# Top-k attention joined with a six-layer local transformer over 2048 tokens

A Trainium2 kernel in raw Bass, and a series of changes to it. Each change is traced through the code, then its result is given.

`front` normalises the input and projects q, k and v; `topk_attention` then handles 32 heads in overlapping periods, and each period works on several neighbouring heads at once. PE computes scores into PSUM, ACT evacuates them to `S`, counts signs against trial thresholds and takes exponentials into `E`, and DVE refines the thresholds, masks `E` and scales the context. Unit flags send doubtful rows to `repair`, after which the local transformer runs and `join` adds the two branches. Within a block, the order between engines and between dependent steps on DVE is kept by explicit semaphore counts; in `topk_attention`, `Steps` keeps DVE's counts from a base per head.

## The inputs

The reference program's inputs, by name, type and shape:

~~~text
L0_attn_x: float32 [2, 1024, 128]
L0_attn_qkv_w: float32 [384, 128]
L0_attn_qkv_b: float32 [384]
L0_attn_out_w: float32 [128, 128]
L0_attn_out_b: float32 [128]
L0_ffn_Wqkv: float32 [6, 128, 3072]
L0_ffn_q_scale: float32 [6, 64]
L0_ffn_k_scale: float32 [6, 64]
L0_ffn_Wo: float32 [6, 1024, 128]
L0_ffn_ln_g: float32 [6, 128]
L0_ffn_ln_b: float32 [6, 128]
L0_ffn_W1: float32 [6, 128, 682]
L0_ffn_b1: float32 [6, 682]
L0_ffn_W2: float32 [6, 341, 128]
L0_ffn_b2: float32 [6, 128]
~~~

## The kernel

This version passes the check below. Parts that the changes do not touch are left out, as marked.

~~~python
from contextlib import ExitStack
import concourse.bass as bass
from concourse import mybir
F32 = mybir.dt.float32
BF16 = mybir.dt.bfloat16
I32 = mybir.dt.int32
ALU = mybir.AluOpType
ACT = mybir.ActivationFunctionType
AX = mybir.AxisListType
ds = bass.ds
SKIP_A = False
FORCE = []
SKIP_B = False
P = 128
BANK = 512
EPS = 1e-5
B, T = 2, 1024
TOK = B * T
TILES = TOK // P
HEADS, HD = 16, 8
K_TOP = int(0.7 * T)
FILL = -10000.0
GROUPS = B * HEADS
QT = T // P
HALF = QT // 2
KBLK = T // P
UNITS = GROUPS * QT
SC = 2.0 ** -40
EXP_SCALE = HD ** -0.5 / SC
Z = -0.5221
DENSITY = 0.3481
WINDOW = 8
SQRT_BITS = float(0x1fbd1df5)
NEXT_UP = 2.0 ** -24 * 1.0001
class Steps:
    def __init__(self, eng, sem, base=0):
        self.eng, self.sem, self.base, self.n = eng, sem, base, 0
# ... lines 38 to 40 left out
    def wait(self):
        self.eng.wait_ge(self.sem, self.base + self.n)
def front(nc, ctx, A, M):
    sb = lambda n, s, d=F32: ctx.enter_context(nc.sbuf_tensor(n, s, d))
    sem = lambda n: ctx.enter_context(nc.semaphore(n))
    ps = M["ps"]
    with ExitStack() as own:
        osb = lambda n, s, d=F32: own.enter_context(nc.sbuf_tensor(n, s, d))
# ... lines 49 to 71 left out
        G = TOK // BANK
# ... lines 73 to 76 left out
            def _(sp):
                loads = [(x0, A["x_t"]), (w, A["a_w"]), (bq, A["a_bq"]), (bk, A["a_bk"]), (bv, A["a_bv"]),
                         (M["hmask"], A["c_hmask"]), (M["ident"], A["c_ident"]), (M["iota8"], A["c_iota8"])]
                for t, a in loads:
                    sp.dma_start(t[:], a).then_inc(s_ld, 16)
                for name in ("pt_out", "pv_done", "ctx_out"):
                    sp.sem_inc(M[name], 2)
                sp.wait_ge(s_ld, 16 * len(loads))
                sp.nop().then_inc(s_end, 1)
            @block.vector
            def _(dve):
                nc.vector.memset(M["mean_w"][:], 1.0 / P).then_inc(s_set, 1)
                nc.vector.memset(M["eps"][:], EPS).then_inc(s_set, 1)
                nc.vector.memset(M["xa"][:], 0.0).then_inc(s_set, 1)
                nc.vector.memset(M["vh"][:], 1.0).then_inc(s_set, 1)
                nc.vector.memset(M["flags"][:], 0.0).then_inc(s_set, 1)
                dve.wait_ge(s_end, 1)
                nc.vector.tensor_scalar(bqs[:], bq[:], SC, None, ALU.mult).then_inc(s_set, 1)
                for g in range(G):
                    dve.wait_ge(s_mean, g + 1)
                    nc.vector.tensor_tensor(col(xc, g), col(x0, g), bank(g), ALU.subtract).then_inc(s_xc, 1)
                for g in range(G):
                    dve.wait_ge(s_sd, g + 1)
                    nc.vector.reciprocal(col(sq, g), col(sq, g)).then_inc(s_rs, 1)
                    dve.wait_ge(s_rs, g + 1)
                    nc.vector.tensor_tensor(col(xn, g), col(xc, g), col(sq, g), ALU.mult).then_inc(s_xn, 1)
                for g in range(G):
                    dve.wait_ge(s_v, 4 * g + 4)
                    nc.vector.tensor_tensor(
                        M["v"][:, 4 * g:4 * g + 4, :], bank(g).rearrange("p (t f) -> p t f", t=4),
                        bv[:].unsqueeze(1).to_broadcast([P, 4, P]), ALU.add).then_inc(s_ve, 1)
            @block.tensor
            def _(pe):
                pe.wait_ge(s_end, 1)
                pe.wait_ge(s_set, 1)
                for g in range(G):
                    nc.tensor.matmul(bank(g), M["mean_w"][:], col(x0, g), start=True, stop=True).then_inc(s_mean, 1)
                for g in range(G):
                    pe.wait_ge(s_sq, g + 1)
                    nc.tensor.matmul(bank(4 + g), M["mean_w"][:], col(sq, g), start=True, stop=True).then_inc(s_var, 1)
                for g in range(G):
                    pe.wait_ge(s_xn, g + 1)
                    nc.tensor.matmul(bank(g), w[:, 0:P], col(xn, g), start=True, stop=True).then_inc(s_qk, 1)
                    nc.tensor.matmul(bank(4 + g), w[:, P:2 * P], col(xn, g), start=True, stop=True).then_inc(s_qk, 1)
                for t in range(TILES):
                    if t % 4 == 0:
                        pe.wait_ge(s_qke, 2 * (t // 4) + 2)
                    nc.tensor.matmul(ps[:, P * t:P * (t + 1)], xn[:, P * t:P * (t + 1)], w[:, 2 * P:3 * P],
                                     start=True, stop=True).then_inc(s_v, 1)
            @block.scalar
            def _(act):
                act.wait_ge(s_set, 6)
                for g in range(G):
                    act.wait_ge(s_xc, g + 1)
                    nc.scalar.activation(col(sq, g), col(xc, g), ACT.Square).then_inc(s_sq, 1)
                for g in range(G):
                    act.wait_ge(s_var, g + 1)
                    nc.scalar.activation(col(sq, g), bank(4 + g), ACT.Sqrt, bias=M["eps"][:]).then_inc(s_sd, 1)
                for g in range(G):
                    act.wait_ge(s_qk, 2 * g + 2)
                    nc.scalar.activation(col(M["q_t"], g), bank(g), ACT.Identity, bias=bqs[:], scale=SC).then_inc(s_qke, 1)
                    nc.scalar.activation(col(M["k_t"], g), bank(4 + g), ACT.Identity, bias=bk[:]).then_inc(s_qke, 1)
            @block.gpsimd
            def _(pool):
                for g in range(G):
                    pool.wait_ge(s_xn, g + 1)
                    if g == 0:
                        pool.wait_ge(s_set, 3)
                    b, at = g * BANK // T, g * BANK % T
                    nc.gpsimd.tensor_copy(M["xa"][:, b, 1 + at:1 + at + BANK], col(xn, g))
def topk_attention(nc, ctx, M):
    ps = M["ps"]
    sem = lambda n: ctx.enter_context(nc.semaphore(n))
# ... lines 150 to 161 left out
    s_pt = sem("probs_t_ready")
    s_h = sem("dve_head_steps")
    s_t = sem("dve_tail_steps")
    s_c = sem("dve_context_steps")
    s_pe, s_pv, s_cx = (M[n] for n in ("pt_out", "pv_done", "ctx_out"))
    with ExitStack() as own:
        sb = lambda n, s, d=F32: own.enter_context(nc.sbuf_tensor(n, s, d))
        S = sb("scores", [P, 2, QT, T])
        E = sb("exps", [P, QT, T])
        U = sb("signed", [P, 4, T])
        Y = sb("pushed", [P, 2, T])
        PT = sb("probs_t", [P, 2, KBLK, P])
        junk_a = sb("junk_act", [P, QT, T], BF16)
        junk_d = U[:].bitcast(BF16).rearrange("p a (b t) -> p (a b) t", b=2)
        qm = sb("q_masked", [P, 2, T])
        st = lambda n: sb(n, [P, 2, QT])
        tot, cnt, mx, nb = (st(n) for n in ("row_sum", "count", "row_max", "exp_bias"))
        pt = sb("points", [P, 2, 4, 2, QT])
        step, diff, diff2 = (sb(n, [P, 2, QT]) for n in ("step", "diff", "diff_far"))
        sig, tmp = sb("sigma", [P, QT]), sb("tmp", [P, QT])
        cross = sb("crossed", [P, 2, QT], I32)
        side, sgn, x, nud, idx, idx2 = (st(n) for n in ("side", "sgn", "signed_thr", "nudged", "idx", "idx_next"))
        thr, num, kth, nxt, bad, tmp2 = (st(n) for n in ("thr", "exact_num", "kth", "next_value", "bad", "off"))
        bn = sb("bn", [P, 2, QT, 6])
        top8 = sb("top8", [P, QT, 8])
        hit = sb("hit", [P, QT, 8])
        pick = sb("pick", [P, QT, 8])
        rden = sb("rden", [P, QT])
        def within(n):
            return not isinstance(n, int) or 0 <= n < GROUPS
        def scores(pe, n, g, tiles):
            b = n // HEADS
            pe.wait_ge(s_qm, n + 1)
            for j in tiles:
                if not (isinstance(n, int) and 8 * n + j < 2):
                    pe.wait_ge(s_ev, QT * n + j - 1)
                for h in range(2):
                    mm = nc.tensor.matmul(ps[:, BANK * (2 * (j % 2) + h):BANK * (2 * (j % 2) + h + 1)],
                                          qm[:, g, P * j:P * (j + 1)],
                                          M["k_t"][:, ds(b * T + BANK * h, BANK)], start=True, stop=True)
                mm.then_inc(s_sc, 1)
        def probs_t(pe, n, j):
            pe.wait_ge(s_p, QT * n + j + 1)
            for h in range(2):
                pe.wait_ge(s_pe, 2 * QT * n + 2 * j + h + 1)
                for c in range(4):
                    mm = nc.tensor.transpose(ps[:, BANK * (4 + h) + P * c:BANK * (4 + h) + P * (c + 1)],
                                             E[:, j, P * (4 * h + c):P * (4 * h + c + 1)], M["ident"][:])
                mm.then_inc(s_pt, 1)
        def pv(pe, n, g, j):
            if j == 0:
                pe.wait_ge(s_vh, n + 1)
            if j == 0:
                pe.wait_ge(s_cx, n + 2)
            pe.wait_ge(s_pe, 2 * QT * n + 2 * j + 4)
            o = BANK * (6 + j // HALF) + 16 * (j % HALF)
            for c in range(KBLK):
                mm = nc.tensor.matmul(ps[:, o:o + HD + 1], PT[:, j % 2, c, :], M["vh"][:, g, c, :],
                                      start=(c == 0), stop=(c == KBLK - 1))
            mm.then_inc(s_pv, 1)
        def turn_ahead(pe, n, g, tiles):
            for j in tiles:
                if j < QT:
                    probs_t(pe, n, j)
                if j > 0:
                    pv(pe, n, g, j - 1)
        AHEAD = 2
        def pe_period(pe, n, g):
            if within(n + 2):
                scores(pe, n + 2, g, range(0, 2))
            if within(n - 1):
                turn_ahead(pe, n - 1, 1 - g, range(AHEAD, QT + 1))
            for j, last in ((0, 5), (1, QT)):
                if within(n + 2):
                    scores(pe, n + 2, g, range(2 + 3 * j, last))
                if within(n):
                    turn_ahead(pe, n, g, (j,))
        def evacuate(act, n, g, tiles):
            for j in tiles:
                if not (isinstance(n, int) and n < 2):
                    act.wait_ge(s_p, QT * n - 2 * QT + j + 1)
                act.wait_ge(s_sc, QT * n + j + 1)
                nc.scalar.activation(S[:, g, j, :], ps[:, 2 * BANK * (j % 2):2 * BANK * (j % 2 + 1)], ACT.Identity,
                                     accum_out=tot[:, g, j:j + 1]).then_inc(s_ev, 1)
        def count(act, n, g, k, tiles):
            if tiles[0] == 0:
                act.wait_ge(s_nt, 4 * n + k + 1)
                if not (isinstance(n, int) and n + k == 0):
                    act.wait_ge(s_ct, 3 * n + k)
            for j in tiles:
                ins = nc.scalar.activation(junk_a[:, j, :], S[:, g, j, :], ACT.Sign, bias=pt[:, g, k, 0, j:j + 1],
                                           accum_out=cnt[:, g, j:j + 1])
            if tiles[-1] == QT - 1:
                ins.then_inc(s_ct, 1)
        def exps(act, n, g, j):
            act.wait_ge(s_mx, n + 1)
            nc.scalar.activation(E[:, j, :], S[:, g, j, :], ACT.Exp, bias=nb[:, g, j:j + 1],
                                 scale=EXP_SCALE).then_inc(s_ex, 1)
        def evacuate_t(act, n, j):
            act.wait_ge(s_pv, QT * n + j + 1)
            for h in range(2):
                act.wait_ge(s_pt, 2 * QT * n + 2 * j + h + 1)
                nc.scalar.activation(PT[:, j % 2, 4 * h:4 * h + 4, :], ps[:, BANK * (4 + h):BANK * (5 + h)],
                                     ACT.Identity).then_inc(s_pe, 1)
        def signed(act, n, g, tiles):
            for j in tiles:
                act.wait_ge(s_sg, n + 1)
                if not (isinstance(n, int) and n == 0 and j < 4):
                    act.wait_ge(s_yp, QT * n + j - 3)
                nc.scalar.activation(U[:, j % 4, :], S[:, g, j, :], ACT.Identity, scale=sgn[:, g, j:j + 1]).then_inc(s_u, 1)
        ONE, TWO, TILE, SIGN = range(4)
        PLAN = ((TILE, 3), (ONE, 4), (TILE, 1), (ONE, 4), (SIGN, 4), (TILE, 1), (TWO, 2), (SIGN, 2), (TILE, 1),
                (TWO, 1), (SIGN, 2), (TILE, 1), (TWO, 5), (TILE, 1))
        def act_period(act, n, g):
            done = [0] * 4
            for what, m in PLAN:
                tiles = range(done[what], done[what] + m)
                done[what] += m
                if what in (ONE, TWO) and within(n + 1):
                    count(act, n + 1, 1 - g, what, tiles)
                elif what == SIGN and within(n):
                    signed(act, n, g, tiles)
                elif what == TILE:
                    for j in tiles:
                        if within(n - 1) and j >= AHEAD:
                            evacuate_t(act, n - 1, j)
                        if within(n):
                            exps(act, n, g, j)
            for j in range(QT):
                if within(n + 2):
                    evacuate(act, n + 2, g, (j,))
                if within(n + 1):
                    count(act, n + 1, 1 - g, 2, (j,))
                if within(n) and j in (4, QT - 1):
                    evacuate_t(act, n, 0 if j == 4 else 1)
        V = nc.vector
        def first_threshold(dve, own_, n, g):
            for j in range(QT):
                dve.wait_ge(s_ev, QT * n + j + 1)
                ins = V.bn_stats(bn[:, g, j, :], S[:, g, j, 0:P])
            own_.did(ins)
            own_.wait()
            own_.did(V.tensor_tensor(sig[:], bn[:, g, :, 2], bn[:, g, :, 5], ALU.add))
            own_.wait()
            own_.did(V.tensor_scalar(sig[:].bitcast(I32), sig[:].bitcast(I32), 0.5,
                                     SQRT_BITS - 3.5 * 2 ** 23, ALU.mult, ALU.add))
            own_.wait()
            own_.did(V.tensor_scalar(tmp[:], sig[:], -Z, None, ALU.mult))
            own_.did(V.tensor_scalar(step[:, 0, :], sig[:], 1.0 / (2 * T * DENSITY), None, ALU.mult))
            own_.did(V.memset(step[:, 1, :], 1.0))
            own_.wait()
            V.scalar_tensor_tensor(out=pt[:, g, 0, 0, :], in0=tot[:, g, :], scalar=-1.0 / T, in1=tmp[:],
                                   op0=ALU.mult, op1=ALU.add).then_inc(s_nt, 1)
        def next_threshold(dve, own_, n, g, k):
            new, old = pt[:, g, k], pt[:, g, max(k - 1, 0)]
            dve.wait_ge(s_ct, 3 * n + k + 1)
# ... lines 318 to 347 left out
        def exact_count(dve, own_, n, g):
# ... lines 349 to 374 left out
            own_.wait()
        def near_values(dve, own_, n, g, batch):
            def pushed(j):
                dve.wait_ge(s_u, QT * n + j + 1)
# ... lines 379 to 381 left out
            def largest(j):
                own_.did(V.max(top8[:, j, :], Y[:, j % 2, :]))
# ... lines 384 to 406 left out
        def flag_step(own_, n, g, step):
            bad_if = lambda value, bound, op: V.scalar_tensor_tensor(
                out=bad[:, g, :], in0=value[:, g, :], scalar=bound, in1=bad[:, g, :], op0=op, op1=ALU.add)
            if step == 0:
                own_.did(hits(g, idx2))
                own_.did(V.tensor_scalar(bad[:, g, :], tot[:, g, :], -(2.0 ** -2), None, ALU.is_lt))
            elif step == 1:
                own_.did(V.tensor_tensor(pick[:], hit[:], top8[:], ALU.mult))
                own_.did(V.tensor_tensor(tmp2[:, g, :], idx[:, g, :], side[:, g, :], ALU.subtract))
            elif step == 2:
                own_.did(V.tensor_reduce(nxt[:, g, :], pick[:], AX.X, ALU.add))
                own_.did(bad_if(tmp2, WINDOW - 1.5, ALU.is_gt))
            elif step == 3:
                own_.did(V.tensor_tensor(nxt[:, g, :], kth[:, g, :], nxt[:, g, :], ALU.is_equal))
                own_.did(bad_if(mx, 2.0 ** -13, ALU.is_gt))
            elif step == 4:
                own_.did(bad_if(nxt, 0.5, ALU.is_gt))
            elif step == 5:
                own_.did(bad_if(mx, 0.9 * FILL / EXP_SCALE, ALU.is_lt))
            elif step == 6:
                own_.did(V.scalar_tensor_tensor(out=M["flags"][:, ds(QT * n, QT)], in0=x[:, g, :],
                                                scalar=0.0, in1=bad[:, g, :], op0=ALU.is_equal, op1=ALU.add))
# ... lines 429 to 431 left out
                dve.wait_ge(s_ex, QT * n + j + 1)
                V.scalar_tensor_tensor(out=E[:, j, :], in0=S[:, g, j, :], scalar=thr[:, g, j:j + 1], in1=E[:, j, :],
                                       op0=ALU.is_ge, op1=ALU.mult).then_inc(s_p, 1)
                own_.wait()
        def context(dve, own_, n):
            b, h = n // HEADS, n % HEADS
            dve.wait_ge(s_pv, 2 + QT * n + QT)
            out = ps[:, BANK * 6:BANK * 8].rearrange("p (x c) -> p x c", x=2)[:, :, 0:16 * HALF]
            out = out.rearrange("p x (j e) -> p x j e", e=16)
            den = rden[:].rearrange("p (x j) -> p x j", x=2)
            own_.did(V.tensor_scalar(den, out[:, :, :, HD], 1e-30, None, ALU.max))
            own_.wait()
            own_.did(V.reciprocal(rden[:], rden[:]))
            own_.wait()
            for xy in range(2):
                ins = V.tensor_tensor(M["ctx"][:, ds(b * QT + HALF * xy, HALF), ds(h * HD, HD)], out[:, xy, :, 0:HD],
                                      den[:, xy, :].unsqueeze(2).to_broadcast([P, HALF, HD]), ALU.mult)
            ins.then_inc(s_cx, 1)
        FIRST_STEPS = 6
        HEAD_STEPS = FIRST_STEPS + 4 + 8 + 10 + 1
        TAIL_STEPS = 10 + QT + 4 + 11
        def dve_period(dve, n, g):
            head = Steps(dve, s_h, HEAD_STEPS * (n + 1)) if within(n + 1) else None
            following = Steps(dve, s_h, HEAD_STEPS * (n + 2)) if within(n + 2) else None
            tail = Steps(dve, s_t, TAIL_STEPS * n) if within(n) else None
            late = Steps(dve, s_c, 2 * (n - 1)) if within(n - 1) else None
            H = lambda f, *a: f(dve, head, n + 1, 1 - g, *a) if head else None
            L = lambda f, *a: f(dve, tail, n, g, *a) if tail else None
            if head:
                head.n = FIRST_STEPS
            L(exact_count)
            H(next_threshold, 0)
            L(near_values, 0)
            L(near_values, 1)
            L(near_values, 2)
            L(near_values, 3)
            L(select)
            H(next_threshold, 1)
            L(probs)
            if late:
                context(dve, late, n - 1)
            H(row_max)
            H(next_threshold, 2)
            if following:
                first_threshold(dve, following, n + 2, g)
                assert following.n == FIRST_STEPS
            assert head is None or head.n == HEAD_STEPS, head.n
            assert tail is None or tail.n == TAIL_STEPS, tail.n
        with nc.Block() as block:
            @block.gpsimd
            def _(pool):
                def q_masked(n, g):
                    if not isinstance(n, int) or n > 1:
                        pool.wait_ge(s_sc, QT * n - QT)
                    nc.gpsimd.tensor_tensor(qm[:, g, :], M["q_t"][:, ds((n // HEADS) * T, T)],
                                            M["hmask"][:, ds(n % HEADS, 1)].to_broadcast([P, T]),
                                            ALU.mult).then_inc(s_qm, 1)
                def v_head(n, g):
                    if not isinstance(n, int) or n > 1:
                        pool.wait_ge(s_pv, QT * n - QT + 2)
                    nc.gpsimd.tensor_copy(M["vh"][:, g, :, 0:HD],
                                          M["v"][:, ds((n // HEADS) * QT, QT), ds((n % HEADS) * HD, HD)]).then_inc(s_vh, 1)
                q_masked(0, 0)
                q_masked(1, 1)
                v_head(0, 0)
                q_masked(2, 0)
                v_head(1, 1)
                with pool.Fori(1, GROUPS // 2 - 1) as i:
                    q_masked(2 * i + 1, 1)
                    v_head(2 * i, 0)
                    q_masked(2 * i + 2, 0)
                    v_head(2 * i + 1, 1)
                q_masked(GROUPS - 1, 1)
                v_head(GROUPS - 2, 0)
                v_head(GROUPS - 1, 1)
            def periods(Fori, period):
                for n in range(-2, 2):
                    period(n, n % 2)
                with Fori(0, GROUPS // 2 - 2) as i:
                    period(2 * i + 2, 0)
                    period(2 * i + 3, 1)
                for n in range(GROUPS - 2, GROUPS + 1):
                    period(n, n % 2)
            @block.tensor
            def _(pe):
                periods(pe.Fori, lambda n, g: pe_period(pe, n, g))
            @block.scalar
            def _(act):
                periods(act.Fori, lambda n, g: act_period(act, n, g))
            @block.vector
            def _(dve):
                periods(dve.Fori, lambda n, g: dve_period(dve, n, g))
def repair(nc, M):
    ps = M["ps"]
    V = nc.vector
    DROP = T - K_TOP
    ROUNDS, AT = DROP // 8, DROP % 8
    FILL_SC = FILL / EXP_SCALE
    with ExitStack() as own:
        sb = lambda n, s, d=F32: own.enter_context(nc.sbuf_tensor(n, s, d))
        sem = lambda n: own.enter_context(nc.semaphore(n))
        marks, marked = sb("unit_marks", [1, UNITS], I32), sb("any_mark", [1, 1], I32)
        marks_f, marked_f = sb("unit_marks_f", [1, UNITS]), sb("any_mark_f", [1, 1])
        before, before_f = sb("marks_before", [1, UNITS], I32), sb("marks_before_f", [1, UNITS])
        qr, vr = sb("q_unit", [P, P]), sb("v_unit", [P, KBLK, HD + 1])
        S, W, X, E = (sb(n, [P, T]) for n in ("r_scores", "r_left", "r_sparse", "r_exps"))
# ... lines 538 to 552 left out
        DVE_STEPS = 2 + 2 * ROUNDS + 12
        def units(eng, work):
            eng.wait_ge(s_m, 8)
            some = eng.value_load(marked[0:1, 0:1], min_val=0, max_val=1)
            with eng.If(some > 0):
                with eng.Fori(0, UNITS) as u:
                    mark = eng.value_load(marks[0:1, ds(u, 1)], min_val=0, max_val=1)
                    with eng.If(mark > 0):
# ... lines 561 to 567 left out
        with nc.Block() as block:
            @block.gpsimd
            def _(pool):
                nc.gpsimd.memset(vr[:], 1.0).then_inc(s_m, 1)
                nc.gpsimd.memset(ones[:], 1.0).then_inc(s_m, 1)
                pool.sem_inc(s_done, 1)
                def work(u, k):
                    n, j = u // QT, u % QT
                    b, h = n // HEADS, n % HEADS
                    pool.wait_ge(s_done, k + 1)
                    nc.gpsimd.tensor_tensor(qr[:], M["q_t"][:, ds(b * T + j * P, P)],
                                            M["hmask"][:, ds(h, 1)].to_broadcast([P, P]), ALU.mult).then_inc(s_op, 1)
                    nc.gpsimd.tensor_copy(vr[:, :, 0:HD], M["v"][:, ds(b * QT, QT), ds(h * HD, HD)]).then_inc(s_op, 1)
                units(pool, work)
# ... lines 582 to 604 left out
            def _(act):
                def work(u, k):
                    act.wait_ge(s_x, k + 1)
                    nc.scalar.activation(E[:], X[:], ACT.Exp, bias=nb[:], scale=EXP_SCALE).then_inc(s_e, 1)
                    act.wait_ge(s_t, k + 1)
                    nc.scalar.activation(pt[:], ps[:, 2 * BANK:4 * BANK], ACT.Identity).then_inc(s_te, 1)
                units(act, work)
            @block.sync
            def _(sp):
                sp.wait_ge(s_m, 8)
            @block.vector
            def _(dve):
# ... lines 617 to 625 left out
                def work(u, k):
                    n, j = u // QT, u % QT
                    b, h = n // HEADS, n % HEADS
                    st = Steps(dve, s_d, DVE_STEPS * k)
                    def ready():
                        st.wait()
# ... lines 632 to 636 left out
                    ready()
                    with dve.Fori(0, ROUNDS) as i:
                        dve.wait_ge(s_d, DVE_STEPS * k + 2 * i + 2)
                        dve.sem_inc(M["passed"], 1)
# ... lines 641 to 673 left out
                    V.tensor_scalar(M["ctx"][:, ds(b * QT + j, 1), ds(h * HD, HD)].rearrange("p a e -> p (a e)"),
                                    out[:, 0:HD], rden[:], None, ALU.mult).then_inc(s_done, 1)
                    assert st.n == DVE_STEPS, st.n
                units(dve, work)
DEPTH = 6
BH, BD = 16, 64
INNER = BH * BD
WIN = 32
PAIRS = BH // 2
DI = int(P * 4 * 2 / 3)
CH = [(0, P), (P, P), (2 * P, DI - 2 * P)]
QK_SCALE = 8.0
MASKED = -1e30
G = TOK // BANK
RSQRT_BITS = float(0x5f3759df)
QK = 2 * INNER
def local_transformer(nc, ctx, A, M):
    ps = M["ps"]
    sem = lambda n: ctx.enter_context(nc.semaphore(n))
    xa, xb = M["xa"], M["xb"]
    V = nc.vector
    with ExitStack() as own:
        sb = lambda n, s, d=F32: own.enter_context(nc.sbuf_tensor(n, s, d))
# ... lines 697 to 766 left out
        s_ge = sem("b_gelu")
        s_h = sem("b_hidden")
        s_o = sem("b_mlp_out")
        s_fo = sem("b_layer_done")
        tile_at = lambda t: (t // QT, (t % QT) * P)
        ring = lambda i: ps[:, BANK * (4 + i % 2):BANK * (5 + i % 2)]
        CREDIT = 12
        V_, CT_, PT_, TQ_, TK_ = "v", "ctx turned", "probs turned", "q turned", "k turned"
        USES = [(V_, 0), (V_, 1), (TQ_, 0), (TK_, 0)]
        for n_ in range(TILES + 1):
            in_period = ((CT_, n_ - 1), (V_, n_ + 2), (PT_, n_), (TQ_, n_ + 1), (TK_, n_ + 1))
            USES += [(what, t) for what, t in in_period if 0 <= t < TILES]
        PLACE = {use: 2 * i for i, use in enumerate(USES)}
        FILLS = {use: 2 * i for i, use in enumerate(u for u in USES if u[0] != V_)}
        def steady(table, step, what, t):
            return table[what, t] if isinstance(t, int) else table[what, 5] + step * (t - 5)
        def emptied(l, what, t, i):
            return 160 * l + steady(PLACE, 10, what, t) + i + 1 + CREDIT
        def filled(l, what, t, i):
            return 8 * TILES * l + steady(FILLS, 8, what, t) + i + 1 + 2
        def layers(eng, section):
            with eng.Fori(0, DEPTH) as l:
                section(l)
        def periods(eng, l, prologue, period, epilogue):
            prologue(l)
            period(l, 0, 0)
            period(l, 1, 1)
            with eng.Fori(0, TILES // 2 - 2) as i:
                period(l, 2 * i + 2, 0)
                period(l, 2 * i + 3, 1)
            period(l, TILES - 2, 0)
            period(l, TILES - 1, 1)
            epilogue(l)
        cols = lambda t, g: t[:, BANK * g:BANK * (g + 1)]
        EARLY = range(G - 1)
        LATE = G - 1
        norm_bank = lambda g: cols(ps, g if g < LATE else 4)
        def within(t):
            return not isinstance(t, int) or 0 <= t < TILES
        with nc.Block() as block:
            @block.sync
            def _(sp):
                sp.dma_start(rot[:], A["b_rot"]).then_inc(s_fix, 16)
                sp.dma_start(mask[:], A["b_mask"]).then_inc(s_fix, 16)
                for s, k in ((s_v, 4), (s_qn, 2), (s_c, CREDIT), (s_yo, 1), (s_co, 1), (s_fo, G), (s_s, 2),
                             (s_f, 2), (s_pv, 2), (s_h, 3), (s_ge, 3), (s_o, 2), (s_e, 1),
                             (s_v2[0], 256), (s_v2[1], 256)):
                    sp.sem_inc(s, k)
# ... lines 815 to 817 left out
                def weights_out(l):
                    sp.dma_start(w_o[:], A["b_wo"][ds(l, 1)].rearrange("l p c n -> (l p) c n")).then_inc(s_wo, 16)
                def weights_mlp(l):
                    for t, a in ((w1, "b_w1"), (w2, "b_w2"), (b1, "b_b1"), (vecs, "b_vecs")):
                        src = A[a][ds(l, 1)]
                        src = src.rearrange("l p c n -> (l p) c n") if a == "b_w2" else src.rearrange("l p n -> (l p) n")
                        sp.dma_start(t[:], src).then_inc(s_wf, 16)
                def v_windows(l, t1, p):
# ... lines 826 to 829 left out
                    for par in range(2):
                        for w in range(4):
                            lo = 64 * par
                            src = vt[WIN * w:WIN * (w + 1), p, par, :]
                            old = vt[WIN * (w - 1):WIN * w, p, par, :] if w else vt[3 * WIN:, 1 - p, par, :]
                            sp.dma_start(v2[lo + WIN:lo + 2 * WIN, p, w, :], src).then_inc(s_v2[p], 16)
                            sp.dma_start(v2[lo:lo + WIN, p, w, :], old).then_inc(s_v2[p], 16)
# ... lines 837 to 840 left out
                def prologue(l):
                    v_windows(l, 0, 0)
                    v_windows(l, 1, 1)
                def period(l, t, p):
                    if within(t + 2):
                        v_windows(l, t + 2, p)
                def section(l):
                    periods(sp, l, prologue, period, lambda l: None)
                    sp.sem_inc(M["passed"], 1)
                    nxt = (l + 1) % DEPTH
# ... lines 851 to 867 left out
            def _(pool):
# ... lines 869 to 873 left out
                def cosines(l, t1):
                    n = TILES * l + t1
                    for i in range(2):
                        pool.wait_ge(s_qn, 2 * n + i + 3)
                        if i == 0:
                            if not (isinstance(t1, int) and t1 == 0):
                                pool.wait_ge(s_r, 2 * n)
                        nc.gpsimd.tensor_tensor(
                            rc[:, BH * i:BH * (i + 1), :], qk[:, BH * i:BH * (i + 1), :],
                            rot_l[:, 2 * i, ds(t1 % QT, 1), :].to_broadcast([P, BH, BD]), ALU.mult).then_inc(s_cos, 1)
                def prologue(l):
                    cosines(l, 0)
                    cosines(l, 1)
                def period(l, t, p):
                    if within(t + 2):
                        cosines(l, t + 2)
                def section(l):
# ... lines 891 to 895 left out
                    pool.wait_ge(s_rot, 4 * (l + 1))
                    periods(pool, l, prologue, period, lambda l: None)
                    pool.wait_ge(s_wf, 64 * (l + 1))
                    for g in range(G):
# ... lines 900 to 907 left out
            def _(pe):
                def free(l, what, t, i):
                    pe.wait_ge(s_c, emptied(l, what, t, i) - 2)
                def project(l, t1, p1, between=lambda i: None):
                    n = TILES * l + t1
# ... lines 913 to 937 left out
                def windows(left, right, heads=range(BH)):
# ... lines 939 to 944 left out
                    return mm
                def scores(l, t, p):
                    n = TILES * l + t
                    pe.wait_ge(s_halo, n + 1)
                    pe.wait_ge(s_co, n + 1)
                    pe.wait_ge(s_c, emptied(l, TK_, t, 1))
                    pe.sem_inc(M["passed"], 1)
                    windows(lambda half, c, w: q_t[half, c, WIN * w:WIN * (w + 1)],
                            lambda half, c, w: k_t[half, p, c, WIN * w:WIN * (w + 2)]).then_inc(s_s, 1)
                def probs_v(l, t, p, *between):
# ... lines 955 to 958 left out
                    pe.sem_inc(M["passed"], 1)
                    cuts = (0, BH // 2, 3 * BH // 4, BH) if between else (0, BH)
                    for i in range(len(cuts) - 1):
                        mm = windows(lambda half, c, w: pt[half, c, WIN * w:WIN * (w + 1)],
# ... lines 963 to 966 left out
                def turn_ctx(l, t, halves=(0, 1)):
                    pe.wait_ge(s_co, TILES * l + t + 2)
                    turn(l, t, CT_, lambda c: cn[:, c, :, :], halves)
                def project_out(l, t, last):
                    pe.wait_ge(s_c, emptied(l, CT_, t, 1))
                    pe.wait_ge(s_c, emptied(l, *last, 0))
                    for c in range(PAIRS):
                        mm = nc.tensor.matmul(ring(0)[:, 0:P], w_o[:, c, :], ct[:, c, :],
# ... lines 975 to 982 left out
                def prologue(l):
# ... lines 984 to 986 left out
                    turn_k(l, 0)
                def period(l, t, p):
                    scores(l, t, p)
                    def ctx_half(i):
# ... lines 991 to 1034 left out
                def up(l, g):
                    pe.wait_ge(s_xn, G * l + g + 1)
                    for c, (o, m) in enumerate(CH):
                        pe.wait_ge(s_ge, 3 * (G * l + g) + c + 1)
                        nc.tensor.matmul(ps[0:m, BANK * (1 + c):BANK * (2 + c)], w1[:, DI + o:DI + o + m], cols(xs, g),
                                         start=True, stop=True).then_inc(s_g, 1)
                        pe.wait_ge(s_h, 3 * (G * l + g) + c + 1)
                        nc.tensor.matmul(ps[0:m, BANK * (5 + c):BANK * (6 + c)], w1[:, o:o + m], cols(xs, g),
                                         start=True, stop=True).then_inc(s_a, 1)
                def down(l, g):
                    pe.wait_ge(s_fo, G + G * l + g)
                    for c, (o, m) in enumerate(CH):
                        pe.wait_ge(s_h, 3 + 3 * (G * l + g) + c + 1)
                        mm = nc.tensor.matmul(ps[:, 0:BANK], w2[0:m, c, :], hid[0:m, g % 2, c, :],
                                              start=(c == 0), stop=(c == 2))
# ... lines 1050 to 1052 left out
            def _(act):
# ... lines 1054 to 1068 left out
                def out_of_ring(i, dst):
                    nc.scalar.activation(dst, ring(i), ACT.Identity).then_inc(s_c, 1)
# ... lines 1071 to 1074 left out
                def v_out(l, t, p, halves=(0, 1)):
# ... lines 1076 to 1078 left out
                    for i in halves:
                        act.wait_ge(s_v, 4 + 2 * n + i + 1)
                        out_of_ring(i, vt[:, p, i, :])
                def turned_out(l, t, what, dst, halves=(0, 1)):
                    for i in halves:
                        act.wait_ge(s_f, filled(l, what, t, i))
                        out_of_ring(i, dst(slice(4 * i, 4 * i + 4)))
                def exps(l, t):
                    act.wait_ge(s_sub, TILES * l + t + 1)
                    nc.scalar.activation(pe_[:].rearrange("p (c r) e -> p r c e", r=2),
                                         sm[:].rearrange("p (r c) e -> p r c e", r=2), ACT.Exp,
                                         scale=QK_SCALE).then_inc(s_e, 1)
# ... lines 1091 to 1093 left out
                def prologue(l):
# ... lines 1095 to 1100 left out
                    qk_out(l, 0, 0)
                def period(l, t, p):
                    if within(t + 1):
                        halo(l, t + 1, 1 - p)
# ... lines 1105 to 1126 left out
                def epilogue(l):
                    turned_out(l, TILES - 1, CT_, lambda c: ct[:, c, :])
# ... lines 1129 to 1151 left out
                def gelus(l, g):
                    for c, (o, m) in enumerate(CH):
                        act.wait_ge(s_g, 3 * (G * l + g) + c + 1)
                        act.wait_ge(s_h, 3 * (G * l + g) + c + 1)
                        nc.scalar.activation(gel[0:m, c, :], ps[0:m, BANK * (1 + c):BANK * (2 + c)], ACT.Gelu,
                                             bias=b1[0:m, 3 + c:4 + c]).then_inc(s_ge, 1)
# ... lines 1158 to 1160 left out
            def _(dve):
                N_STEPS, S_STEPS = 13 + 4, 3
                def normed(l, t1):
# ... lines 1164 to 1173 left out
                    for _ in range(3):
# ... lines 1175 to 1179 left out
                        st.wait()
                    dve.wait_ge(s_cos, 2 * n) if not (isinstance(t1, int) and t1 == 0) else None
                    for i in range(2):
                        V.tensor_tensor(qk[:, BH * i:BH * (i + 1), :],
# ... lines 1184 to 1242 left out
                def prologue(l):
                    for t in range(2):
                        normed(l, t)
                        rotated(l, t)
                def period(l, t, p):
                    softmax(l, t)
                    row_sums(l, t)
                    if within(t + 2):
                        normed(l, t + 2)
                    elif t == TILES - 2:
                        for g in EARLY:
                            centred(l, g)
                    else:
                        rstd(l, 0)
                    context(l, t)
                    if within(t - 1):
                        added(l, t - 1)
                    if within(t + 2):
                        rotated(l, t + 2)
# ... lines 1262 to 1285 left out
                def hidden(l, g):
                    dve.wait_ge(s_o, G * l + g + 1)
                    for c, (o, m) in enumerate(CH):
                        dve.wait_ge(s_ge, 3 + 3 * (G * l + g) + c + 1)
                        dve.wait_ge(s_a, 3 * (G * l + g) + c + 1)
                        V.scalar_tensor_tensor(out=hid[0:m, g % 2, c, :], in0=ps[0:m, BANK * (5 + c):BANK * (6 + c)],
                                               scalar=b1[0:m, c:c + 1], in1=gel[0:m, c, :],
                                               op0=ALU.add, op1=ALU.mult).then_inc(s_h, 1)
                def mlp_added(l, g):
                    b, at = g * BANK // T, g * BANK % T
# ... lines 1296 to 1300 left out
def join(nc, A, M, out):
    ps = M["ps"]
    V = nc.vector
    with ExitStack() as own:
        sb = lambda n, s: own.enter_context(nc.sbuf_tensor(n, s, F32))
        sem = lambda n: own.enter_context(nc.semaphore(n))
# ... lines 1307 to 1313 left out
            def _(sp):
                for t, a in ((x0, "x_t"), (w, "a_wo"), (bias, "a_bo")):
                    sp.dma_start(t[:], A[a]).then_inc(s_ld, 16)
                for g in range(G):
                    sp.wait_ge(s_1, 3 * g + 3)
                    sp.dma_start(out[:, BANK * g:BANK * (g + 1)], col(y, g)).then_inc(s_out, 16)
                sp.wait_ge(s_out, 16 * G)
            @block.tensor
            def _(pe):
                for g in range(G):
                    for t in range(4 * g, 4 * g + 4):
                        mm = nc.tensor.transpose(ps[:, P * t:P * (t + 1)], M["ctx"][:, t, :], M["ident"][:])
                    mm.then_inc(s_t, 1)
                pe.wait_ge(s_ld, 48)
                for g in range(G):
                    pe.wait_ge(s_te, g + 1)
                    nc.tensor.matmul(ps[:, BANK * (4 + g):BANK * (5 + g)], w[:], col(ct, g), start=True, stop=True).then_inc(s_y, 1)
            @block.scalar
            def _(act):
                for g in range(G):
                    act.wait_ge(s_t, g + 1)
                    nc.scalar.activation(col(ct, g), col(ps, g), ACT.Identity).then_inc(s_te, 1)
            @block.vector
            def _(dve):
                dve.wait_ge(s_ld, 48)
                for g in range(G):
                    b, at = g * BANK // T, g * BANK % T
                    dve.wait_ge(s_y, g + 1)
                    V.tensor_scalar(col(y, g), ps[:, BANK * (4 + g):BANK * (5 + g)], bias[:], None, ALU.add).then_inc(s_1, 1)
                    dve.wait_ge(s_1, 3 * g + 1)
                    V.tensor_tensor(col(y, g), col(y, g), col(x0, g), ALU.add).then_inc(s_1, 1)
                    dve.wait_ge(s_1, 3 * g + 2)
                    V.tensor_tensor(col(y, g), col(y, g), M["xa"][:, b, 1 + at:1 + at + BANK], ALU.add).then_inc(s_1, 1)
def build(nc, A, out):
    with ExitStack() as ctx:
        sb = lambda n, s, d=F32: ctx.enter_context(nc.sbuf_tensor(n, s, d))
        M = {
            "ps": ctx.enter_context(nc.psum_tensor("ps", [P, 8 * BANK], F32)),
# ... lines 1352 to 1354 left out
        M["passed"] = ctx.enter_context(nc.semaphore("waits_passed"))
        with ExitStack() as own:
            sa = lambda n, s, d=F32: own.enter_context(nc.sbuf_tensor(n, s, d))
# ... lines 1358 to 1362 left out
            for name in ("pt_out", "pv_done", "ctx_out"):
                M[name] = own.enter_context(nc.semaphore(name))
            front(nc, own, A, M)
            if not SKIP_A:
                topk_attention(nc, own, M)
                if FORCE:
                    with nc.semaphore("zz") as zz, nc.Block() as block:
                        @block.vector
                        def _(dve):
                            for f in FORCE:
                                nc.vector.memset(M["flags"][:, f:f + 1], 1.0).then_inc(zz, 1)
                            dve.wait_ge(zz, len(FORCE))
                repair(nc, M)
            else:
                with nc.semaphore("zz") as zz, nc.Block() as block:
                    @block.vector
                    def _(dve):
                        nc.vector.memset(M["ctx"][:], 0.0).then_inc(zz, 1)
                        dve.wait_ge(zz, 1)
# ... lines 1382 to 1435 left out
def kernel(**inputs):
# ... lines 1437 to 1441 left out
    A = {k: nc.dram_tensor(k, a.shape, F32, kind="ExternalInput").ap() for k, a in arrays.items()}
    out = nc.dram_tensor("out_t", (P, TOK), F32, kind="ExternalOutput").ap()
# ... lines 1444 to 1447 left out
~~~

## The check

Each version is built for the chip and then run in the instruction-level simulator with its race detector on. The run must end, and the outputs must be finite and agree with the reference within bounds. A version can fail by a data race (a PSUM bank conflict among them), a semaphore race, a deadlock, NaN or inf, wrong values, a read of memory that it has not written, or a refusal by the build. The simulator fills memory that was never written with NaN and refuses most reads of bytes that still belong to an earlier tile.

## Change 1, to the kernel above

~~~diff
--- before.py
+++ after.py
@@ -269,24 +269,22 @@
                 if not (isinstance(n, int) and n == 0 and j < 4):
                     act.wait_ge(s_yp, QT * n + j - 3)
                 nc.scalar.activation(U[:, j % 4, :], S[:, g, j, :], ACT.Identity, scale=sgn[:, g, j:j + 1]).then_inc(s_u, 1)
-        ONE, TWO, TILE, SIGN = range(4)
-        PLAN = ((TILE, 3), (ONE, 4), (TILE, 1), (ONE, 4), (SIGN, 4), (TILE, 1), (TWO, 2), (SIGN, 2), (TILE, 1),
-                (TWO, 1), (SIGN, 2), (TILE, 1), (TWO, 5), (TILE, 1))
+        SIGN = 3
+        BESIDE = ((), ((0, 3),), ((0, 3),), ((0, 2),), ((SIGN, 4),), ((SIGN, 2), (1, 2)), ((SIGN, 2), (1, 3)), ((1, 3),))
         def act_period(act, n, g):
-            done = [0] * 4
-            for what, m in PLAN:
-                tiles = range(done[what], done[what] + m)
-                done[what] += m
-                if what in (ONE, TWO) and within(n + 1):
-                    count(act, n + 1, 1 - g, what, tiles)
-                elif what == SIGN and within(n):
-                    signed(act, n, g, tiles)
-                elif what == TILE:
-                    for j in tiles:
-                        if within(n - 1) and j >= AHEAD:
-                            evacuate_t(act, n - 1, j)
-                        if within(n):
-                            exps(act, n, g, j)
+            done = [0, 0, 0, 0]
+            for j in range(QT):
+                if within(n - 1) and j >= AHEAD:
+                    evacuate_t(act, n - 1, j)
+                if within(n):
+                    exps(act, n, g, j)
+                for k, m in BESIDE[j]:
+                    tiles = range(done[k], done[k] + m)
+                    if k == SIGN and within(n):
+                        signed(act, n, g, tiles)
+                    if k != SIGN and within(n + 1):
+                        count(act, n + 1, 1 - g, k, tiles)
+                    done[k] += m
             for j in range(QT):
                 if within(n + 2):
                     evacuate(act, n + 2, g, (j,))
@@ -457,11 +455,10 @@
             late = Steps(dve, s_c, 2 * (n - 1)) if within(n - 1) else None
             H = lambda f, *a: f(dve, head, n + 1, 1 - g, *a) if head else None
             L = lambda f, *a: f(dve, tail, n, g, *a) if tail else None
-            if head:
-                head.n = FIRST_STEPS
+            H(first_threshold)
             L(exact_count)
+            L(near_values, 0)
             H(next_threshold, 0)
-            L(near_values, 0)
             L(near_values, 1)
             L(near_values, 2)
             L(near_values, 3)
~~~

ACT's PLAN becomes the per-tile table BESIDE, and dve_period now calls first_threshold for the coming head at the period's start and runs near_values batch 0 ahead of next_threshold 0. Two things are to be checked: whether near_values batch 0 needs only signed tiles that ACT issues before waiting on next_threshold 0, and whether s_h and s_nt advance per head by exactly the amounts their waits assume.

In `BESIDE`, ACT signs tiles 0 to 3 at j = 4, and tiles 4 and 5 ahead of `(1, 2)`, its first wait on `next_threshold` 0. `near_values` is called four times for eight tiles, and `pushed` waits on `s_u` for its own tile. The tiles of batch 0 are signed by then, so no circle arises.

`first_threshold` takes six `own_.did` steps and is still called for head n + 2 at the period's end. In period -2 `following` serves head 0 from base 0, and its last `own_.wait()` sees `s_h` at 6. In period -1 `H(first_threshold)` serves head 0 again, counting from 0. After eight `V.bn_stats`, its first `own_.wait()` asks for 1, which the old 6 meets. The `V.tensor_tensor` into `sig` then reads `bn` unordered; the Trainium skill's page "VectorE: DVE Perf Modes" says that the drain between DVE ops does not make a same-engine read-after-write safe.

`s_nt` also gains an extra count, releasing ACT's count 1 early. That stands behind eight 1024-wide activations; the `bn` read follows eight 128-wide statistics and is met first.

Verdict: it fails with a data race.

Result: the version failed with a data race.

~~~text
RaceCondition: Single-core race (core 0)
READ(bn) without proper synchronization with prior op WRITE(bn) which is DVE instruction #37, but this READ is only synchronized with DVE instructions through #35.
Prior Instruction I-2698 : DVE BNStats wait:S[scores_in_sbuf]>=1 out=[dt.float32@bn_set:[[96, 128], [1, 6]]] in=[dt.float32@scores_set:[[16384, 128], [1, 128]]] 
Current Instruction I-2714 : DVE TensorTensor wait:S[dve_head_steps]>=1 out=[dt.float32@sigma_set:[[8, 128], [1, 8]]] in=[dt.float32@bn_set+2:[[96, 128], [6, 8]], dt.float32@bn_set+5:[[96, 128], [6, 8]]] op=AluOpType.add  update:S[dve_head_steps]++1
~~~

## Change 2, to the kernel above

~~~diff
--- before.py
+++ after.py
@@ -189,10 +189,10 @@
         rden = sb("rden", [P, QT])
         def within(n):
             return not isinstance(n, int) or 0 <= n < GROUPS
-        def scores(pe, n, g, tiles):
+        def scores(pe, n, g):
             b = n // HEADS
             pe.wait_ge(s_qm, n + 1)
-            for j in tiles:
+            for j in range(QT):
                 if not (isinstance(n, int) and 8 * n + j < 2):
                     pe.wait_ge(s_ev, QT * n + j - 1)
                 for h in range(2):
@@ -219,23 +219,12 @@
                 mm = nc.tensor.matmul(ps[:, o:o + HD + 1], PT[:, j % 2, c, :], M["vh"][:, g, c, :],
                                       start=(c == 0), stop=(c == KBLK - 1))
             mm.then_inc(s_pv, 1)
-        def turn_ahead(pe, n, g, tiles):
-            for j in tiles:
-                if j < QT:
-                    probs_t(pe, n, j)
-                if j > 0:
-                    pv(pe, n, g, j - 1)
-        AHEAD = 2
-        def pe_period(pe, n, g):
-            if within(n + 2):
-                scores(pe, n + 2, g, range(0, 2))
-            if within(n - 1):
-                turn_ahead(pe, n - 1, 1 - g, range(AHEAD, QT + 1))
-            for j, last in ((0, 5), (1, QT)):
-                if within(n + 2):
-                    scores(pe, n + 2, g, range(2 + 3 * j, last))
-                if within(n):
-                    turn_ahead(pe, n, g, (j,))
+        def pe_tail(pe, n, g):
+            probs_t(pe, n, 0)
+            for j in range(QT):
+                if j + 1 < QT:
+                    probs_t(pe, n, j + 1)
+                pv(pe, n, g, j)
         def evacuate(act, n, g, tiles):
             for j in tiles:
                 if not (isinstance(n, int) and n < 2):
@@ -269,31 +258,27 @@
                 if not (isinstance(n, int) and n == 0 and j < 4):
                     act.wait_ge(s_yp, QT * n + j - 3)
                 nc.scalar.activation(U[:, j % 4, :], S[:, g, j, :], ACT.Identity, scale=sgn[:, g, j:j + 1]).then_inc(s_u, 1)
-        ONE, TWO, TILE, SIGN = range(4)
-        PLAN = ((TILE, 3), (ONE, 4), (TILE, 1), (ONE, 4), (SIGN, 4), (TILE, 1), (TWO, 2), (SIGN, 2), (TILE, 1),
-                (TWO, 1), (SIGN, 2), (TILE, 1), (TWO, 5), (TILE, 1))
+        SIGN = 3
+        BESIDE = (((0, 4),), ((0, 3),), ((0, 1), (SIGN, 4)), ((SIGN, 2), (1, 2)), ((SIGN, 2), (1, 3)), ((1, 3),), (), ())
         def act_period(act, n, g):
-            done = [0] * 4
-            for what, m in PLAN:
-                tiles = range(done[what], done[what] + m)
-                done[what] += m
-                if what in (ONE, TWO) and within(n + 1):
-                    count(act, n + 1, 1 - g, what, tiles)
-                elif what == SIGN and within(n):
-                    signed(act, n, g, tiles)
-                elif what == TILE:
-                    for j in tiles:
-                        if within(n - 1) and j >= AHEAD:
-                            evacuate_t(act, n - 1, j)
-                        if within(n):
-                            exps(act, n, g, j)
+            done = [0, 0, 0, 0]
+            for j in range(QT):
+                if within(n - 1):
+                    evacuate_t(act, n - 1, j)
+                if within(n):
+                    exps(act, n, g, j)
+                for k, m in BESIDE[j]:
+                    tiles = range(done[k], done[k] + m)
+                    if k == SIGN and within(n):
+                        signed(act, n, g, tiles)
+                    if k != SIGN and within(n + 1):
+                        count(act, n + 1, 1 - g, k, tiles)
+                    done[k] += m
             for j in range(QT):
                 if within(n + 2):
                     evacuate(act, n + 2, g, (j,))
                 if within(n + 1):
                     count(act, n + 1, 1 - g, 2, (j,))
-                if within(n) and j in (4, QT - 1):
-                    evacuate_t(act, n, 0 if j == 4 else 1)
         V = nc.vector
         def first_threshold(dve, own_, n, g):
             for j in range(QT):
@@ -457,11 +442,10 @@
             late = Steps(dve, s_c, 2 * (n - 1)) if within(n - 1) else None
             H = lambda f, *a: f(dve, head, n + 1, 1 - g, *a) if head else None
             L = lambda f, *a: f(dve, tail, n, g, *a) if tail else None
-            if head:
-                head.n = FIRST_STEPS
+            H(first_threshold)
             L(exact_count)
+            L(near_values, 0)
             H(next_threshold, 0)
-            L(near_values, 0)
             L(near_values, 1)
             L(near_values, 2)
             L(near_values, 3)
@@ -514,7 +498,12 @@
                     period(n, n % 2)
             @block.tensor
             def _(pe):
-                periods(pe.Fori, lambda n, g: pe_period(pe, n, g))
+                def period(n, g):
+                    if within(n - 1):
+                        pe_tail(pe, n - 1, 1 - g)
+                    if within(n + 2):
+                        scores(pe, n + 2, g)
+                periods(pe.Fori, period)
             @block.scalar
             def _(act):
                 periods(act.Fori, lambda n, g: act_period(act, n, g))
~~~

PE now runs a head's whole tail before the next scores, ACT follows a BESIDE table, and dve_period opens with first_threshold and near_values batch 0. Two things are to be checked: whether every first_threshold call in a period fits the per-head bases of s_h and s_nt, and whether exps overwrites E[:, j] only after probs_t has transposed the previous head's tile.

`Steps.wait` waits for `self.base + self.n`, and head m has base 29 * m. A period that has both heads now calls `first_threshold` twice: `H(first_threshold)` for head n + 1 and, at the end, the `following` call for head n + 2. Head 0 gets it in period -2, whose last `own_.wait()` sees `s_h` at 6, and again in period -1 from a fresh `head` with n = 0. There eight `V.bn_stats` write `bn`, one `did` makes n 1, and `own_.wait()` asks for 1. The old 6 satisfies it, so the `V.tensor_tensor` into `sig` reads `bn` with nothing ordering it behind those writes.

`s_nt` also gains one count too many per head, which would free ACT's count 1 early. That stands behind eight activations over 1024 columns, so the `bn` read is met first.

For `E[:, j]`, `evacuate_t(act, n - 1, j)` stands ahead of `exps` and waits on `s_pt` for both halves of the tile. `probs_t` increments it with the last transpose of each half, so this place holds. The race on `bn` remains.

Verdict: it fails with a data race.

Result: the version failed with a data race.

~~~text
RaceCondition: Single-core race (core 0)
READ(bn) without proper synchronization with prior op WRITE(bn) which is DVE instruction #37, but this READ is only synchronized with DVE instructions through #35.
Prior Instruction I-2684 : DVE BNStats wait:S[scores_in_sbuf]>=1 out=[dt.float32@bn_set:[[96, 128], [1, 6]]] in=[dt.float32@scores_set:[[16384, 128], [1, 128]]] 
Current Instruction I-2700 : DVE TensorTensor wait:S[dve_head_steps]>=1 out=[dt.float32@sigma_set:[[8, 128], [1, 8]]] in=[dt.float32@bn_set+2:[[96, 128], [6, 8]], dt.float32@bn_set+5:[[96, 128], [6, 8]]] op=AluOpType.add  update:S[dve_head_steps]++1
~~~

## Change 3, to the kernel above

~~~diff
--- before.py
+++ after.py
@@ -269,24 +269,22 @@
                 if not (isinstance(n, int) and n == 0 and j < 4):
                     act.wait_ge(s_yp, QT * n + j - 3)
                 nc.scalar.activation(U[:, j % 4, :], S[:, g, j, :], ACT.Identity, scale=sgn[:, g, j:j + 1]).then_inc(s_u, 1)
-        ONE, TWO, TILE, SIGN = range(4)
-        PLAN = ((TILE, 3), (ONE, 4), (TILE, 1), (ONE, 4), (SIGN, 4), (TILE, 1), (TWO, 2), (SIGN, 2), (TILE, 1),
-                (TWO, 1), (SIGN, 2), (TILE, 1), (TWO, 5), (TILE, 1))
+        SIGN = 3
+        BESIDE = ((), ((0, 3),), ((0, 3),), ((0, 2),), ((SIGN, 4),), ((SIGN, 2), (1, 2)), ((SIGN, 2), (1, 3)), ((1, 3),))
         def act_period(act, n, g):
-            done = [0] * 4
-            for what, m in PLAN:
-                tiles = range(done[what], done[what] + m)
-                done[what] += m
-                if what in (ONE, TWO) and within(n + 1):
-                    count(act, n + 1, 1 - g, what, tiles)
-                elif what == SIGN and within(n):
-                    signed(act, n, g, tiles)
-                elif what == TILE:
-                    for j in tiles:
-                        if within(n - 1) and j >= AHEAD:
-                            evacuate_t(act, n - 1, j)
-                        if within(n):
-                            exps(act, n, g, j)
+            done = [0, 0, 0, 0]
+            for j in range(QT):
+                if within(n - 1) and j >= AHEAD:
+                    evacuate_t(act, n - 1, j)
+                if within(n):
+                    exps(act, n, g, j)
+                for k, m in BESIDE[j]:
+                    tiles = range(done[k], done[k] + m)
+                    if k == SIGN and within(n):
+                        signed(act, n, g, tiles)
+                    if k != SIGN and within(n + 1):
+                        count(act, n + 1, 1 - g, k, tiles)
+                    done[k] += m
             for j in range(QT):
                 if within(n + 2):
                     evacuate(act, n + 2, g, (j,))
~~~

The PLAN list that orders ACT's count, signed and per-tile work is replaced by a table, BESIDE, read after each tile's evacuate_t and exps. Two things are to be checked: whether each count pass and signed still covers all eight tiles in order, with one s_ct increment per pass, and whether ACT's s_nt and s_yp waits can be met given DVE's order of next_threshold and near_values.

`BESIDE` gives pass 0 three, three and two tiles at j = 1, 2, 3; `SIGN` four, two and two at j = 4, 5, 6; and pass 1 two, three and three at j = 5, 6, 7. `done[k]` carries each start on, so all three cover 0 to 7 in order. `count` waits only if `tiles[0] == 0` and increments `s_ct` only if `tiles[-1] == QT - 1`. With pass 2 in the loop behind, that is three per head, which `3 * n + k` assumes.

Pass 0 needs `s_nt` from `first_threshold`, run at the end of the preceding period. `next_threshold` 0 waits for `s_ct` of pass 0 and stands ahead of every `near_values` call, so pass 1 is released without any signed tile.

`pushed(j)` waits for signed tile j, and signed tile j waits for `s_yp` at `QT * n + j - 3`, the push four tiles back. Tiles 0 to 3 start that chain, and no `next_threshold` call stands between the batches. `next_threshold` 1 follows them and waits for pass 1, which ACT completes in the same loop.

Verdict: it passes the check.

Result: the version passed the check.

## Change 4, on top of change 3

~~~diff
--- before.py
+++ after.py
@@ -189,10 +189,10 @@
         rden = sb("rden", [P, QT])
         def within(n):
             return not isinstance(n, int) or 0 <= n < GROUPS
-        def scores(pe, n, g, tiles):
+        def scores(pe, n, g):
             b = n // HEADS
             pe.wait_ge(s_qm, n + 1)
-            for j in tiles:
+            for j in range(QT):
                 if not (isinstance(n, int) and 8 * n + j < 2):
                     pe.wait_ge(s_ev, QT * n + j - 1)
                 for h in range(2):
@@ -219,25 +219,14 @@
                 mm = nc.tensor.matmul(ps[:, o:o + HD + 1], PT[:, j % 2, c, :], M["vh"][:, g, c, :],
                                       start=(c == 0), stop=(c == KBLK - 1))
             mm.then_inc(s_pv, 1)
-        def turn_ahead(pe, n, g, tiles):
-            for j in tiles:
-                if j < QT:
-                    probs_t(pe, n, j)
-                if j > 0:
-                    pv(pe, n, g, j - 1)
-        AHEAD = 2
-        def pe_period(pe, n, g):
-            if within(n + 2):
-                scores(pe, n + 2, g, range(0, 2))
-            if within(n - 1):
-                turn_ahead(pe, n - 1, 1 - g, range(AHEAD, QT + 1))
-            for j, last in ((0, 5), (1, QT)):
-                if within(n + 2):
-                    scores(pe, n + 2, g, range(2 + 3 * j, last))
-                if within(n):
-                    turn_ahead(pe, n, g, (j,))
-        def evacuate(act, n, g, tiles):
-            for j in tiles:
+        def pe_tail(pe, n, g):
+            probs_t(pe, n, 0)
+            for j in range(QT):
+                if j + 1 < QT:
+                    probs_t(pe, n, j + 1)
+                pv(pe, n, g, j)
+        def evacuate(act, n, g):
+            for j in range(QT):
                 if not (isinstance(n, int) and n < 2):
                     act.wait_ge(s_p, QT * n - 2 * QT + j + 1)
                 act.wait_ge(s_sc, QT * n + j + 1)
@@ -270,11 +259,12 @@
                     act.wait_ge(s_yp, QT * n + j - 3)
                 nc.scalar.activation(U[:, j % 4, :], S[:, g, j, :], ACT.Identity, scale=sgn[:, g, j:j + 1]).then_inc(s_u, 1)
         SIGN = 3
-        BESIDE = ((), ((0, 3),), ((0, 3),), ((0, 2),), ((SIGN, 4),), ((SIGN, 2), (1, 2)), ((SIGN, 2), (1, 3)), ((1, 3),))
+        BESIDE = (((0, 3),), ((0, 3),), ((0, 2), (SIGN, 2)), ((SIGN, 2), (1, 1)), ((1, 3), (SIGN, 2)),
+                  ((1, 3), (SIGN, 2), (1, 1)), ((2, 3),), ((2, 5),))
         def act_period(act, n, g):
             done = [0, 0, 0, 0]
             for j in range(QT):
-                if within(n - 1) and j >= AHEAD:
+                if within(n - 1):
                     evacuate_t(act, n - 1, j)
                 if within(n):
                     exps(act, n, g, j)
@@ -285,13 +275,8 @@
                     if k != SIGN and within(n + 1):
                         count(act, n + 1, 1 - g, k, tiles)
                     done[k] += m
-            for j in range(QT):
-                if within(n + 2):
-                    evacuate(act, n + 2, g, (j,))
-                if within(n + 1):
-                    count(act, n + 1, 1 - g, 2, (j,))
-                if within(n) and j in (4, QT - 1):
-                    evacuate_t(act, n, 0 if j == 4 else 1)
+            if within(n + 2):
+                evacuate(act, n + 2, g)
         V = nc.vector
         def first_threshold(dve, own_, n, g):
             for j in range(QT):
@@ -445,34 +430,28 @@
                 ins = V.tensor_tensor(M["ctx"][:, ds(b * QT + HALF * xy, HALF), ds(h * HD, HD)], out[:, xy, :, 0:HD],
                                       den[:, xy, :].unsqueeze(2).to_broadcast([P, HALF, HD]), ALU.mult)
             ins.then_inc(s_cx, 1)
-        FIRST_STEPS = 6
-        HEAD_STEPS = FIRST_STEPS + 4 + 8 + 10 + 1
+        HEAD_STEPS = 6 + 4 + 8 + 10 + 1
         TAIL_STEPS = 10 + QT + 4 + 11
         def dve_period(dve, n, g):
             head = Steps(dve, s_h, HEAD_STEPS * (n + 1)) if within(n + 1) else None
-            following = Steps(dve, s_h, HEAD_STEPS * (n + 2)) if within(n + 2) else None
             tail = Steps(dve, s_t, TAIL_STEPS * n) if within(n) else None
             late = Steps(dve, s_c, 2 * (n - 1)) if within(n - 1) else None
             H = lambda f, *a: f(dve, head, n + 1, 1 - g, *a) if head else None
             L = lambda f, *a: f(dve, tail, n, g, *a) if tail else None
-            if head:
-                head.n = FIRST_STEPS
+            H(first_threshold)
             L(exact_count)
+            L(near_values, 0)
             H(next_threshold, 0)
-            L(near_values, 0)
             L(near_values, 1)
             L(near_values, 2)
             L(near_values, 3)
+            H(next_threshold, 1)
             L(select)
-            H(next_threshold, 1)
             L(probs)
             if late:
                 context(dve, late, n - 1)
+            H(next_threshold, 2)
             H(row_max)
-            H(next_threshold, 2)
-            if following:
-                first_threshold(dve, following, n + 2, g)
-                assert following.n == FIRST_STEPS
             assert head is None or head.n == HEAD_STEPS, head.n
             assert tail is None or tail.n == TAIL_STEPS, tail.n
         with nc.Block() as block:
@@ -512,7 +491,12 @@
                     period(n, n % 2)
             @block.tensor
             def _(pe):
-                periods(pe.Fori, lambda n, g: pe_period(pe, n, g))
+                def period(n, g):
+                    if within(n - 1):
+                        pe_tail(pe, n - 1, 1 - g)
+                    if within(n + 2):
+                        scores(pe, n + 2, g)
+                periods(pe.Fori, period)
             @block.scalar
             def _(act):
                 periods(act.Fori, lambda n, g: act_period(act, n, g))
~~~

PE runs a head's full tail before the next scores, ACT moves the third count ahead of a single evacuate, and DVE moves first_threshold to the period's start and reorders other calls. Two things are to be checked: whether the s_u, s_nt and s_ct waits between BESIDE and dve_period form no cycle, and whether evacuate_t precedes exps so that E[:, j] is free when overwritten.

ACT's table issues pass 0 at j = 0 to 2, signed tiles 0 and 1 at j = 2 and tiles 2 and 3 at j = 3, and only then pass 1. DVE runs `first_threshold`, which releases pass 0, then `near_values` 0, which pushes tiles 0 to 3, already signed. `next_threshold` 0 follows with pass 0 complete and releases pass 1.

Signed tiles 4 to 7 wait on `s_yp` for pushes 0 to 3, from tiles signed earlier. They precede the last tile of pass 1, so `near_values` 1 to 3 can run before `next_threshold` 1 waits for that pass. Pass 2 then needs `next_threshold` 1, and `next_threshold` 2 needs pass 2: each wait points to earlier work.

`evacuate_t(act, n - 1, j)` now runs for every j, directly ahead of `exps`. It waits for `s_pt` at 2j + 1 and 2j + 2 beyond `2 * QT * (n - 1)`. `probs_t` attaches those increments to the last transpose of each half, and the Trainium skill's page "TensorE: Matmul & The Clock Gate" states that matmuls complete in program order. Both halves of `E[:, j]` have been read when ACT overwrites it.

Verdict: it passes the check.

Result: the version passed the check.

## Change 5, on top of change 4

~~~diff
--- before.py
+++ after.py
@@ -225,8 +225,8 @@
                 if j + 1 < QT:
                     probs_t(pe, n, j + 1)
                 pv(pe, n, g, j)
-        def evacuate(act, n, g):
-            for j in range(QT):
+        def evacuate(act, n, g, tiles):
+            for j in tiles:
                 if not (isinstance(n, int) and n < 2):
                     act.wait_ge(s_p, QT * n - 2 * QT + j + 1)
                 act.wait_ge(s_sc, QT * n + j + 1)
@@ -259,8 +259,7 @@
                     act.wait_ge(s_yp, QT * n + j - 3)
                 nc.scalar.activation(U[:, j % 4, :], S[:, g, j, :], ACT.Identity, scale=sgn[:, g, j:j + 1]).then_inc(s_u, 1)
         SIGN = 3
-        BESIDE = (((0, 3),), ((0, 3),), ((0, 2), (SIGN, 2)), ((SIGN, 2), (1, 1)), ((1, 3), (SIGN, 2)),
-                  ((1, 3), (SIGN, 2), (1, 1)), ((2, 3),), ((2, 5),))
+        BESIDE = (((0, 4),), ((0, 3),), ((0, 1), (SIGN, 4)), ((SIGN, 2), (1, 2)), ((SIGN, 2), (1, 3)), ((1, 3),), (), ())
         def act_period(act, n, g):
             done = [0, 0, 0, 0]
             for j in range(QT):
@@ -275,8 +274,11 @@
                     if k != SIGN and within(n + 1):
                         count(act, n + 1, 1 - g, k, tiles)
                     done[k] += m
-            if within(n + 2):
-                evacuate(act, n + 2, g)
+            for j in range(QT):
+                if within(n + 2):
+                    evacuate(act, n + 2, g, (j,))
+                if within(n + 1):
+                    count(act, n + 1, 1 - g, 2, (j,))
         V = nc.vector
         def first_threshold(dve, own_, n, g):
             for j in range(QT):
@@ -430,18 +432,21 @@
                 ins = V.tensor_tensor(M["ctx"][:, ds(b * QT + HALF * xy, HALF), ds(h * HD, HD)], out[:, xy, :, 0:HD],
                                       den[:, xy, :].unsqueeze(2).to_broadcast([P, HALF, HD]), ALU.mult)
             ins.then_inc(s_cx, 1)
-        HEAD_STEPS = 6 + 4 + 8 + 10 + 1
+        FIRST_STEPS = 6
+        HEAD_STEPS = FIRST_STEPS + 4 + 8 + 10 + 1
         TAIL_STEPS = 10 + QT + 4 + 11
         def dve_period(dve, n, g):
             head = Steps(dve, s_h, HEAD_STEPS * (n + 1)) if within(n + 1) else None
+            following = Steps(dve, s_h, HEAD_STEPS * (n + 2)) if within(n + 2) else None
             tail = Steps(dve, s_t, TAIL_STEPS * n) if within(n) else None
             late = Steps(dve, s_c, 2 * (n - 1)) if within(n - 1) else None
             H = lambda f, *a: f(dve, head, n + 1, 1 - g, *a) if head else None
             L = lambda f, *a: f(dve, tail, n, g, *a) if tail else None
-            H(first_threshold)
+            if head:
+                head.n = FIRST_STEPS
             L(exact_count)
+            H(next_threshold, 0)
             L(near_values, 0)
-            H(next_threshold, 0)
             L(near_values, 1)
             L(near_values, 2)
             L(near_values, 3)
@@ -450,8 +455,11 @@
             L(probs)
             if late:
                 context(dve, late, n - 1)
+            H(row_max)
             H(next_threshold, 2)
-            H(row_max)
+            if following:
+                first_threshold(dve, following, n + 2, g)
+                assert following.n == FIRST_STEPS
             assert head is None or head.n == HEAD_STEPS, head.n
             assert tail is None or tail.n == TAIL_STEPS, tail.n
         with nc.Block() as block:
~~~

The third count is interleaved with evacuate again, first_threshold for the head after next moves to the period's end, and row_max and next_threshold 0 run earlier. Two things are to be checked: whether s_h and s_nt stay in step with head.n starting at FIRST_STEPS, and whether evacuate's s_p and s_sc waits can be met while next_threshold 2 awaits the interleaved count.

`HEAD_STEPS` is 29 and `FIRST_STEPS` is 6. Head m gets `first_threshold` once, as `following` in period m - 2 with base 29 * m; the assertion there fixes its count at 6. Head m - 1 has just ended at 29 steps, so `s_h` starts at that base. In period m - 1, `head.n = FIRST_STEPS` resumes at 6 on the same base, and the tail and `late` use `s_t` and `s_c`. `s_nt` gets its first count for head m behind `next_threshold` 2 of head m - 1, in the order of `4 * n + k + 1`.

`evacuate(act, n + 2, g, (j,))` waits for `s_p` at QT * n + j + 1, from `probs` of head n. DVE issues all of `probs` before `next_threshold` 2, and its needs, pass 1 and eight `exps`, stand in ACT's first loop.

`s_sc` comes from PE's `scores`, behind `pe_tail` of head n - 1, whose eight `evacuate_t` are also in that loop. Of ACT's evacuations, `scores` tile j needs only those up to j - 2. The interleaved pass 2 needs `next_threshold` 1, which precedes `select`, so the pass ends and releases `next_threshold` 2.

Verdict: it passes the check.

Result: the version passed the check.
